# A change to a kernel

A Trainium2 kernel in raw Bass. Each change is traced through the code before it is run; then its result is given, and at the end why.

## The inputs

From the reference program:

~~~python
kernel_name = 'mk_audio_tower_d1_tok_audfeat512_r4_428c8b'
~~~

The reference program's inputs, by name, type and shape:

~~~text
x: float32 [16, 512, 128]
L0_tok_W0: float32 [128, 1024]
L0_tok_b0: float32 [128]
L0_tok_pos0: float32 [1, 127, 128]
L0_tok_W1: float32 [128, 2048]
L0_tok_b1: float32 [128]
L0_tok_pos1: float32 [1, 63, 128]
L0_tok_W2: float32 [128, 4096]
L0_tok_b2: float32 [128]
L0_tok_pos2: float32 [1, 31, 128]
L0_tok_scale_emb: float32 [3, 128]
L0_attn_w_qkv: float32 [384, 128]
L0_attn_w_agg: float32 [128, 128]
L0_attn_b_agg: float32 [128]
L0_ffn_expert_weights: float32 [1024, 2]
L0_ffn_expert_indices: int32 [1024, 2]
L0_ffn_w1: float32 [8, 128, 512]
L0_ffn_w2: float32 [8, 512, 128]
~~~

## The kernel

This version passes the check below. Parts that the changes do not touch are left out, as marked.

~~~python
from contextlib import ExitStack
import concourse.bass as bass
from concourse import mybir
F32 = mybir.dt.float32
F32R = mybir.dt.float32r
I32 = mybir.dt.int32
U32 = mybir.dt.uint32
ALU = mybir.AluOpType
ACT = mybir.ActivationFunctionType
AX_X = mybir.AxisListType.X
P = 128
BATCH, CTX = 16, 512
PATCHES = (8, 16, 32)
N_SCALE = tuple((CTX - p) // (p // 2) + 1 for p in PATCHES)
N_AT = (0, N_SCALE[0], N_SCALE[0] + N_SCALE[1])
N = sum(N_SCALE)
N0 = 104
N1 = N - N0
TILE_N = (N0, N1)
NE = N + 1
NB = -(-N // 32)
TAPS = sum(PATCHES)
TAP_AT = (0, PATCHES[0], PATCHES[0] + PATCHES[1])
GROUP = 8
GROUPS = BATCH // GROUP
HEADS, DH = 8, 16
HALF = HEADS // 2
EPS = 1e-5
PHASES = 4
T_FFN, TOP_K, EXPERTS, FFN = 1024, 2, 8, 512
FC = FFN // P
N_TILES = T_FFN * TOP_K // P + EXPERTS - 1
FFN_B = -(-T_FFN // N)
FJ = 2 * FFN_B
COLS = FJ * TOP_K
def ffn_rows(b, t):
    return max(0, min(TILE_N[t], T_FFN - N * b - N0 * t))
FFN_TILES = [(b, t) for b in range(FFN_B) for t in range(2) if ffn_rows(b, t)]
def table(b, t):
    return FFN_B * t + b
ROW = 132
# ... lines 42 to 48 stand in the diff
assert TILES_BEFORE[-1] == N_TILES
WT_PARTS = ((0, 4), (4, 8), (8, 16), (16, 24), (24, 32), (32, 40), (40, 48), (48, 56))
X_SUBS = (2, 2)
X_PARTS = (tuple((0, 0, ph, ph + 1) for ph in range(PHASES))
           + tuple((g, sub, ph, ph + 2) for g, sub in ((0, 1), (1, 0), (1, 1)) for ph in (0, 2)))
def unit(scale, g, b0, nb):
    return scale, g, ((0, N_SCALE[scale], b0, nb),)
UNITS = (unit(0, 0, 0, 4), unit(1, 0, 0, 4), unit(2, 0, 0, 8), unit(0, 0, 4, 4), unit(1, 0, 4, 4),
         unit(0, 1, 0, 4), unit(1, 1, 0, 8), unit(2, 1, 0, 8), unit(0, 1, 4, 4))
FIRST = 3
UNIT_AT = {0: 0, 1: 127, 2: 190}
PLAN = {-2: (0, 3, 11, 0, 0, 0), -1: (0, 4, 6, 0, 12, 12), 0: (16, 8, 0, 0, 7, 8), 1: (0, 5, 4, 0, 9, 6), 2: (0, 5, 5, 0, 9, 5),
        3: (0, 4, 5, 0, 16, 10), 4: (0, 8, 8, 0, 14, 6), 5: (0, 8, 8, 0, 12, 6), 6: (0, 5, 4, 0, 9, 6)}
PLACES = 6
MAX_ROW = (1, 3)
FIRST_ZEROS = 13
LAST_ZEROS = (3, 3)
FIRSTS = (0, 1, 2, 0)
SECOND = (1, 2, 0, 1)
C_IDENT, C_TRI, C_ONES, C_IOTA = 0, P, 2 * P, 3 * P
C_THR = C_IOTA + COLS * EXPERTS
C_LT = C_THR + P
C_TILE = C_LT + 64
C_IDS = C_TILE + N_TILES * EXPERTS
C_SEL = C_IDS + COLS
C_FREE = C_SEL + 2 * P
C_END = C_FREE + 1
def piece_cols(piece):
    return piece[1] * piece[3]
FIRST_TAPS = (0, 1, 4, 5, 2, 3, 6, 7)
def steps_of(u):
    scale, g, pieces = UNITS[u]
    if u == 0:
        return [(u, k, i, c) for k in range(3) for c in FIRST_TAPS for i in range(len(pieces))]
    ks = (0, 1, 2) if u < FIRST else (0, 2, 1)
    return [(u, k, i, c) for i in range(len(pieces)) for k in ks for c in range(PATCHES[scale])]
LEFT = [s for u in range(FIRST, len(UNITS)) for s in steps_of(u)]
def unit_ends():
    ends, at = {}, 0
    for c in sorted(PLAN):
        for half in range(2):
            much = sum(PLAN[c][3:] if half else PLAN[c][:3])
            for s in LEFT[at:at + much]:
                if s == steps_of(s[0])[-1]:
                    assert s is LEFT[at + much - 1], (c, half, s)
                    ends[(c, half)] = s[0]
            at += much
    assert at == len(LEFT), (at, len(LEFT))
    return ends
UNIT_ENDS = unit_ends()
def units_for(b):
    return 1 + max(u for u, (scale, g, pieces) in enumerate(UNITS)
                   if any(GROUP * g + p[2] <= b < GROUP * g + p[2] + p[3] for p in pieces))
def x_parts_for(g, piece, taps):
    first, n, b0, nb = piece
    size = GROUP // X_SUBS[g]
    subs = range(b0 // size, (b0 + nb - 1) // size + 1)
    phases = {c % PHASES for c in taps}
    return 1 + max(m for m, (gg, sub, p0, p1) in enumerate(X_PARTS)
                   if gg == g and sub in subs and phases & set(range(p0, p1)))
def build(nc, x0, x1, wt, pos, bias, wqkv, wagg, bagg, consts, ew, ei, w1, w2, z0, out):
    with ExitStack() as ctx:
        def sb(name, shape, dt=F32):
            return ctx.enter_context(nc.sbuf_tensor(name, shape, dt))
        def sem(name):
            return ctx.enter_context(nc.semaphore(name))
        x_of = (x0, x1)
        bias_sb = sb("bias_sb", [P, 6])
        comb = sb("comb", [P, N])
        wqkv_sb = sb("wqkv_sb", [P, 3, P])
        wagg_sb = sb("wagg_sb", [P, P])
        bagg_sb = sb("bagg_sb", [P, P])
        c_sb = sb("c_sb", [P, C_END])
        ident_r = sb("ident_r", [P, P], F32R)
        hT = sb("hT", [P, GROUPS, GROUP, N])
        h_sb = sb("h_sb", [P, 2, P])
        hb = sb("hb", [P, 4, 2, P])
        stats = sb("stats", [P, 2, 6])
        mv = sb("mv", [P, 2, 2])
        var_eps = sb("var_eps", [P, 2])
# ... lines 129 to 164 left out
        zs = sb("zs", [P, ROUND, ROW])
# ... lines 166 to 199 left out
        w2_sb = sb("w2_sb", [P, EXPERTS, FC, P])
        w1_now = sb("w1_now", [P, ROUND, FFN])
        w2_now = sb("w2_now", [P, ROUND, FC, P])
        hidT = sb("hidT", [P, ROUND, FC, P])
        zsT = sb("zsT", [P, ROUND, P])
        y_sb = sb("y_sb", [P, 2, ROUND, P])
        nmaxT = sb("nmaxT", [P, NE], F32R)
        sel_r = sb("sel_r", [P, 2, P], F32R)
        s_ps = ctx.enter_context(nc.psum_tensor("s_ps", [P, 4, 512], F32))
        m_ps = ctx.enter_context(nc.psum_tensor("m_ps", [P, 3, 512], F32))
        e_ps = ctx.enter_context(nc.psum_tensor("e_ps", [P, 512], F32))
# ... lines 211 to 265 left out
        w1_ready, w2_ready, hid_done, hidT_ready = sem("w1_ready"), sem("w2_ready"), sem("hid_done"), sem("hidT_ready")
# ... lines 267 to 272 left out
        def _(sp):
# ... lines 274 to 336 left out
            def load_zs(n):
# ... lines 338 to 341 left out
                sp.dma_start(zs[:, 0:ROUND_TILES[n], :],
                             z_dram[TILES_BEFORE[n] * P:TILES_BEFORE[n + 1] * P, :].rearrange("(i p) d -> p i d", p=P)
                             ).then_inc(zs_in, 16)
            for c in range(-1, BATCH + 1):
# ... lines 346 to 356 left out
                if 0 <= n < ROUNDS - 2:
# ... lines 358 to 365 left out
            for i in range(2):
                sp.wait_ge(y_out[i], 16 * sum(ROUND_TILES[i::2]))
                sp.wait_ge(stored[i], 32 * len([b for b in range(FFN_B, BATCH) if b % 2 == i]))
        @block.gpsimd
        def _(pool):
# ... lines 371 to 429 left out
            def scatter_y(n, i):
                if not (0 <= n < ROUNDS and i < ROUND_TILES[n]):
                    return
                if n == ROUNDS - 1:
# ... lines 434 to 438 left out
                if i:
                    pool.wait_ge(y_out[n % 2], 16 * (sum(ROUND_TILES[n % 2:n:2]) + i))
                elif n:
                    pool.wait_ge(y_out[(n - 1) % 2], 16 * sum(ROUND_TILES[(n - 1) % 2:n:2]))
# ... lines 443 to 448 left out
            def fetch_w1(n, lo, hi):
                if not 0 <= n < ROUNDS:
                    return
                for i in range(lo, min(hi, ROUND_TILES[n])):
                    e = pool.value_load(te_i[0:1, TILES_BEFORE[n] + i:TILES_BEFORE[n] + i + 1],
                                        min_val=0, max_val=EXPERTS - 1)
                    if n:
                        pool.wait_ge(hid_done, TILES_BEFORE[n - 1] + i + 1)
                    g.tensor_copy(w1_now[:, i, :],
                                  w1_sb[:, bass.ds(e, 1), :].rearrange("p a f -> p (a f)")).then_inc(w1_ready, 1)
            def fetch_w2(n):
                if not 0 <= n < ROUNDS:
                    return
                for i in range(ROUND_TILES[n]):
# ... lines 463 to 468 left out
            for c in range(-2, BATCH):
                n, b = c - E0, c - 2
                if n == 0:
                    pool.wait_ge(w1_in, 16 * EXPERTS // 2)
                    pool.wait_ge(tok_done, len(UNITS))
                    fetch_w1(0, 0, ROUND)
# ... lines 475 to 496 left out
                if 0 < n <= ROUNDS and paced:
# ... lines 498 to 507 left out
                if n >= 0:
                    fetch_w1(n + 1, 2, ROUND)
                if 0 < n <= ROUNDS and paced:
# ... lines 511 to 518 left out
        def _(act):
# ... lines 520 to 556 left out
                s.copy(o_raw[:].rearrange("p r j i -> p r (j i)")[:, :, 0:N],
                       m_ps[:, 0, 0:2 * N].rearrange("p (r n) -> p r n", r=2)).then_inc(o_raw_ready, 1)
            def weigh_y(n):
                if not 0 <= n < ROUNDS - 1:
                    return
                act.wait_ge(y_done, n + 1)
                if n >= 2:
                    act.wait_ge(y_out[n % 2], 16 * sum(ROUND_TILES[n % 2:n:2]))
                act.wait_ge(slot_w_ready, n + 1)
                for i in range(ROUND_TILES[n]):
                    at = TILES_BEFORE[n] + i
                    s.activation(y_sb[:, n % 2, i, :], e_ps[:, i * P:(i + 1) * P], ACT.Copy,
                                 scale=slot_w[:, at:at + 1]).then_inc(y_ready, 1)
            def last_y(i):
                n, at = ROUNDS - 1, TILES_BEFORE[ROUNDS - 1] + i
                act.wait_ge(y_done, ROUNDS)
                if i == 0:
                    act.wait_ge(y_out[n % 2], 16 * sum(ROUND_TILES[n % 2:n:2]))
                    act.wait_ge(slot_w_ready, n + 1)
                s.activation(y_sb[:, n % 2, i, :], e_ps[:, i * P:(i + 1) * P], ACT.Copy,
                             scale=slot_w[:, at:at + 1]).then_inc(y_last, 1)
            def last_exps(b):
                act.wait_ge(w1_ready, N_TILES)
                for i, (banks, f, blk) in enumerate(zip(SECOND, (0, 0, 1, 1), (0, 1, 0, 1))):
                    n = TILE_N[blk]
                    if i == 2:
                        o_raw_copy(b - 1)
                    act.wait_ge(s2_done, 2 * b + i + 1)
                    s.activation(last_probs[0:n, blk, 2 * f:2 * f + 2].rearrange("p t u n -> p t (u n)"),
                                 pair_of(banks)[0:n, :, 0:2 * NE], ACT.Exp, scale=DH ** -0.5).then_inc(probs_ready, 1)
            def gelu(n, i):
                if not (0 <= n < ROUNDS and i < ROUND_TILES[n]):
                    return
                act.wait_ge(hid_done, TILES_BEFORE[n] + i + 1)
                s.activation(hidT[:, i].rearrange("p c s -> p (c s)"), e_ps[:] if i % 2 else m_ps[:, 1, :],
                             ACT.Gelu).then_inc(hidT_ready, 1)
            def load_table(func):
                s.activation(warm[func][:], c_sb[:, C_ONES:C_ONES + 1], func)
            def hi_w(n):
                lo, hi = WT_PARTS[n]
                act.wait_ge(wt_in[n], 16)
                s.copy(w_hi[:, lo:hi], w_raw[:, lo:hi]).then_inc(w_hi_ready, 1)
            def hi_x(m):
                g, sub, p0, p1 = X_PARTS[m]
                act.wait_ge(x_in[m], 16)
                s.copy(x_hi[g][:, sub, p0:p1], x_raw[g][:, sub, p0:p1]).then_inc(x_hi_ready, 1)
            def counts_copy():
                act.wait_ge(counted, 2)
                s.copy(counts[:].rearrange("p a c e -> p (a c e)"),
                       s_ps[:, 3, 0:2 * COLS * EXPERTS]).then_inc(counts_ready, 1)
            for m in range(2):
                lo, hi = WT_PARTS[m]
                s.dma_start(w_raw[:, lo:hi], wt[:, lo:hi]).then_inc(wt_in[m], 16)
            hi_w(0)
            hi_x(0)
            hi_x(1)
            hi_w(1)
            hi_x(2)
            hi_x(3)
            hi_w(2)
            hi_w(3)
            hi_x(4)
            hi_x(5)
            hi_w(4)
            hi_w(5)
            hi_w(6)
            hi_w(7)
            counts_copy()
            act.wait_ge(consts_in, 16)
            load_table(ACT.Exp)
            act.wait_ge(pads_set, 1)
            for c in range(-2, BATCH):
                n = c - E0
                experts = 0 <= n < ROUNDS
                if c == BATCH - 1:
                    half_nmaxT_copy(c)
                    last_exps(c)
                    continue
                if experts:
                    load_table(ACT.Gelu)
# ... lines 637 to 648 stand in the diff
                    gelu(n, 0)
                gelu(n, 1)
                gelu(n, 2)
                if experts:
                    load_table(ACT.Exp)
                elif 0 <= c + 1 < BATCH:
                    qk_high(c + 1)
                if not experts and c + 2 < BATCH:
                    h_copy(c + 2)
                if c == -1:
                    place_first()
                if c == -2:
                    hi_x(6)
                    hi_x(7)
                if c == 0:
                    hi_x(8)
                    hi_x(9)
                if 0 <= c < BATCH:
                    exps(c, 0)
                if n == ROUNDS - 1:
                    last_y(0)
                if 0 <= c < BATCH:
                    exps(c, 1)
                if n == ROUNDS - 1:
                    last_y(1)
            act.wait_ge(h1_ready, BATCH + 1)
            s.dma_start(out[BATCH - 1][N0:N, :], h1[0:N1, (BATCH - 1) % 2, 1, :]).then_inc(stored[(BATCH - 1) % 2], 16)
        @block.vector
        def _(dve):
            v = nc.vector
            v.memset(m_ps[:], 0.0).then_inc(psum_set, 1)
            def hT_evac(u):
                scale, g, pieces = UNITS[u]
                bank = s_ps[:, u] if u <= FIRST else e_ps
                dve.wait_ge(tok_done, u + 1)
                at = 0
                for i, (first, n, b0, nb) in enumerate(pieces):
                    a = UNIT_AT[scale] + first
                    size = GROUP // X_SUBS[g]
                    subs = max(1, nb // size)
                    ps = bank[:, at:at + n * nb].rearrange("p (s n b) -> p s b n", s=subs, n=n)
                    at += n * nb
                    ins = v.tensor_tensor(
                        hT[:, g, b0:b0 + nb, a:a + n].rearrange("p (s b) n -> p s b n", s=subs), ps,
                        comb[:, a:a + n].unsqueeze(1).unsqueeze(1).to_broadcast([P, subs, nb // subs, n]),
                        ALU.add)
                ins.then_inc(hT_ready, 1)
            def lo_w(n):
                lo, hi = WT_PARTS[n]
                dve.wait_ge(w_hi_ready, n + 1)
                v.tensor_tensor(w_lo[:, lo:hi], w_raw[:, lo:hi], w_hi[:, lo:hi].bitcast(F32),
                                ALU.subtract).then_inc(w_lo_ready, 1)
            def lo_x(m):
                g, sub, p0, p1 = X_PARTS[m]
                dve.wait_ge(x_hi_ready, m + 1)
                v.tensor_tensor(x_lo[g][:, sub, p0:p1], x_raw[g][:, sub, p0:p1],
                                x_hi[g][:, sub, p0:p1].bitcast(F32), ALU.subtract).then_inc(x_lo_ready, 1)
            steps = [0]
            def link(ins):
                steps[0] += 1
                ins.then_inc(route, 1)
                dve.wait_ge(route, steps[0])
            def prepare_consts():
                dve.wait_ge(consts_in, 16)
                v.tensor_copy(ident_r[:], ident).then_inc(consts_r, 1)
            def prepare_comb():
                dve.wait_ge(small_in, 32)
                for i in range(3):
                    cs = comb[:, N_AT[i]:N_AT[i] + N_SCALE[i]]
                    v.tensor_scalar(cs, cs, bias_sb[:, i:i + 1], bias_sb[:, 3 + i:4 + i], ALU.add,
                                    ALU.add).then_inc(comb_ready, 1)
                for a in ahead:
                    v.memset(a[:, 0:16, :], 0.0).then_inc(comb_ready, 1)
                dve.wait_ge(comb_ready, 5)
            def route_onehot():
                dve.wait_ge(idx_in, 16)
                link(v.tensor_copy(ei_f[:], ei_sb[:].rearrange("p j k -> p (j k)")))
                v.tensor_tensor(onehot[:], ei_f[:].unsqueeze(2).to_broadcast([P, COLS, EXPERTS]),
                                c_sb[:, C_IOTA:C_IOTA + COLS * EXPERTS].rearrange("p (c e) -> p c e", e=EXPERTS),
                                ALU.is_equal).then_inc(onehot_ready, 1)
            def route_ahead():
                dve.wait_ge(counts_ready, 1)
                link(v.tensor_copy(ahead[0][:, 16:], counts[:, 0]))
                at = 0
                for d in (1, 2, 4, 8, 16):
                    link(v.tensor_tensor(ahead[1 - at][:, 16:], ahead[at][:, 16:],
                                         ahead[at][:, 16 - d:16 + COLS - d], ALU.add))
                    at = 1 - at
            def route_tiles():
                total = ahead[1][:, 15 + COLS, :]
                link(v.tensor_tensor(cmp_t[:], total.unsqueeze(2).to_broadcast([P, EXPERTS, 16]),
                                     c_sb[:, C_THR:C_THR + P].rearrange("p (e m) -> p e m", m=16), ALU.is_gt))
                link(v.tensor_reduce(tiles_e[:], cmp_t[:], AX_X, ALU.add))
                link(v.tensor_tensor(lt_t[:], tiles_e[:].unsqueeze(1).to_broadcast([P, EXPERTS, EXPERTS]),
                                     c_sb[:, C_LT:C_LT + 64].rearrange("p (e f) -> p e f", f=EXPERTS), ALU.mult))
                link(v.tensor_reduce(base_e[:], lt_t[:], AX_X, ALU.add))
            def route_ends():
                link(v.tensor_tensor(end_e[:], base_e[:], tiles_e[:], ALU.add))
                link(v.tensor_scalar(base_s[:], base_e[:], float(P), None, ALU.mult))
            def route_pairs():
                dve.wait_ge(ew_in, 16)
                ids = c_sb[:, C_IDS:C_IDS + COLS].rearrange("p (j k) -> p j k", k=TOP_K)
                e = ei_f[:].rearrange("p (j k) -> p j k", k=TOP_K)
                v.tensor_copy(ids_t[:], ids)
                link(v.tensor_tensor(same[:], e[:, :, 0], e[:, :, 1], ALU.is_equal))
                v.tensor_scalar(same_id[:], same[:], NO_TOKEN, None, ALU.mult)
                link(v.tensor_tensor(same_w[:], same[:], ew_sb[:, :, 1], ALU.mult))
                v.tensor_tensor(ew_sb[:, :, 0], ew_sb[:, :, 0], same_w[:], ALU.add)
# ... lines 757 to 888 left out
            def zsT_evac(n):
                if not 0 <= n < ROUNDS:
                    return
                m = ROUND_TILES[n]
# ... lines 893 to 920 left out
            for c in range(-2, BATCH + 1):
# ... lines 922 to 934 left out
                if 0 < n < ROUNDS:
# ... lines 936 to 953 left out
                if c - 1 >= 0 and not 0 < n < ROUNDS:
# ... lines 955 to 982 left out
        def _(pe):
            def tok(u, k, i, c):
# ... lines 985 to 1007 left out
                mm = pe.matmul(dst, w_part[:, t, :], src,
                               start=((u, k, i, c) == at_piece[0]), stop=((u, k, i, c) == at_piece[-1]))
                if (u, k, i, c) == steps_of(u)[-1]:
                    mm.then_inc(tok_done, 1)
# ... lines 1012 to 1034 left out
            def h_turn(b):
# ... lines 1036 to 1039 left out
                if 0 <= n < ROUNDS:
                    pe.wait_ge(hidT_ready, TILES_BEFORE[n] + (ROUND_TILES[n] - 1) // 2 * 2 + 1)
# ... lines 1042 to 1048 left out
            def project_qk(b):
# ... lines 1050 to 1054 left out
                for w in range(2):
                    mm = pe.matmul(m_ps[:, 0, w * N:(w + 1) * N], wqkv_sb[:, w, :], zT[:], start=True, stop=True)
                mm.then_inc(qk_done, 1)
# ... lines 1058 to 1062 left out
            def four(dst, a, b, blk, u, start, stop, heads=range(HALF)):
                n = TILE_N[blk]
                for i, t in enumerate(heads):
                    rs = slice(32 * t, 32 * t + 32)
                    mm = pe.matmul(dst[0:n, i, u * NE:(u + 1) * NE], a[rs, u, N0 * blk:N0 * blk + n],
                                   b[rs, u, :], start=start, stop=stop)
                return mm
            def s1(b, blk):
# ... lines 1071 to 1078 left out
                for u in range(2):
                    four(s_ps, q_hi(b), k_a(b), blk, u, True, False)
                    mm = four(s_ps, q_lo(b), k_b(b), blk, u, False, True)
                mm.then_inc(s1_done, 1)
            def s1_pair(b, i):
# ... lines 1084 to 1095 left out
                for u in range(2):
                    four(dst, q_hi(b), k_a(b), blk, u, True, False, heads)
                    mm = four(dst, q_lo(b), k_b(b), blk, u, False, True, heads)
                mm.then_inc(s1_done, 1)
            def place_pair(b, f):
                pe.wait_ge(max_ready, 4 * b + 2 + 2 * f)
                if f == 0:
                    pe.wait_ge(y_last, ROUND_TILES[-1])
                for blk in range(2):
                    n = TILE_N[blk]
                    w = N0 if blk == 0 else NE - N0
                    mm = pe.matmul(e_ps[64 * f:64 * f + 64, N0 * blk:N0 * blk + w],
                                   nmax[0:n, blk, 2 * f:2 * f + 2].rearrange("p t r -> p (t r)").bitcast(F32),
                                   ident[0:n, 0:w], start=True, stop=True)
                mm.then_inc(max_placed, 1)
# ... lines 1111 to 1120 left out
            def s2_pair_maxima(b, i):
# ... lines 1122 to 1124 left out
                    pe.wait_ge(nmaxT_ready, 1)
                else:
                    pe.wait_ge(max_half, 1)
                pe.wait_ge(consts_r, 2)
                for u in range(2):
                    for t in range(2):
                        rs = slice(32 * (2 * f + t), 32 * (2 * f + t) + 32)
                        mm = pe.matmul(dst[0:n, t, u * NE:(u + 1) * NE], sel_r[rs, u, 0:n], nmaxT[rs, :],
                                       start=False, stop=(u == 1))
                mm.then_inc(s2_done, 1)
            def place_max(b):
                pe.wait_ge(max_ready, b * 4 + 4)
                pe.wait_ge(zT_ready, b + 2)
                for blk in range(2):
                    n = TILE_N[blk]
                    w = N0 if blk == 0 else NE - N0
                    mm = pe.matmul(m_ps[:, 2, N0 * blk:N0 * blk + w], nmax[0:n, blk].rearrange("p t r -> p (t r)"),
                                   ident_r[0:n, 0:w], start=True, stop=True)
                mm.then_inc(max_placed, 1)
            def s2(b, blk):
                if blk == 0:
                    pe.wait_ge(max_ready, 4 * b + 4)
                else:
                    pe.wait_ge(probs_ready, 4 * b + 2)
                for u in range(2):
                    four(s_ps, k_a(b), q_hi(b), blk, u, u == 0, False)
                pe.wait_ge(max_in, b + 1)
                for u in range(2):
                    mm = four(s_ps, k_b(b), q_max, blk, u, False, u == 1)
                mm.then_inc(s2_done, 1)
            def pv(b, rs=range(2)):
                pe.wait_ge(probs_ready, b * 4 + 4)
                pe.wait_ge(v_ready, b + 2)
                if b:
                    pe.wait_ge(h1_ready, b)
                for r in rs:
                    for blk in range(2):
                        n = TILE_N[blk]
                        for t in range(HALF):
                            mm = pe.matmul(m_ps[32 * t:32 * t + 32, 0, r * N:(r + 1) * N],
                                           v_aug[0:n, b % 2, blk, HALF * r + t, :],
                                           probs[0:n, blk, t, r, 0:N], start=(blk == 0), stop=(blk == 1))
                if rs[-1] == 1:
                    mm.then_inc(pv_done, 1)
            def last_pv(b, blk):
                pe.wait_ge(probs_ready, b * 4 + 3 + blk)
                if blk == 0:
                    pe.wait_ge(v_ready, b + 1)
                    pe.wait_ge(pads_set, 3)
                n = TILE_N[blk]
                for r in range(2):
                    for t in range(HALF):
                        mm = pe.matmul(m_ps[32 * t:32 * t + 32, r, 0:N], v_aug[0:n, b % 2, blk, HALF * r + t, :],
                                       last_probs[0:n, blk, t, r, 0:N], start=(blk == 0), stop=(blk == 1))
                    if blk:
                        mm.then_inc(pv_done, 1)
            def aggregate(b):
                pe.wait_ge(oT_ready, b + 1)
                bank = agg_bank(b)
                if b + 1 < BATCH - 1:
                    pe.wait_ge(qk_lo_ready, b + 3)
                else:
                    pe.wait_ge(max_half, 1)
                    pe.wait_ge(nmaxT_ready, 1)
                pe.matmul(bank[0:N0, 0:P], o_T[:, 0:N0], wagg_sb[:], start=True, stop=True)
                pe.matmul(bank[0:N1, P:2 * P], o_T[:, N0:N], wagg_sb[:], start=True, stop=True).then_inc(agg_done, 1)
            def last_aggregate(b):
                pe.wait_ge(oT_ready, b + 1)
                pe.wait_ge(probs_ready, 4 * b + 4)
                pe.matmul(s_ps[0:N0, 0, 0:P], o_T[:, 0:N0], wagg_sb[:], start=True, stop=True).then_inc(agg_done, 1)
                pe.matmul(s_ps[0:N1, 1, 0:P], o_T[:, N0:N], wagg_sb[:], start=True, stop=True).then_inc(agg_done, 1)
            def zs_turn(n):
                if not 0 <= n < ROUNDS:
                    return
                pe.wait_ge(zs_in, 16 * (n + 1))
                if n:
                    pe.wait_ge(hidT_ready, TILES_BEFORE[n - 1] + 2)
                else:
                    pe.wait_ge(hT_ready, len(UNITS))
                    pe.wait_ge(w2_in, 16 * EXPERTS // 2)
# ... lines 1205 to 1211 stand in the diff
                pe.wait_ge(w1_ready, TILES_BEFORE[n] + i + 1)
                if i == 0:
                    pe.wait_ge(h_ready, min(E0 + n + 2, BATCH))
                elif i == 1:
                    if n:
# ... lines 1217 to 1226 stand in the diff
                for i in range(lo, min(hi, ROUND_TILES[n])):
                    pe.wait_ge(w2_ready, TILES_BEFORE[n] + i + 1)
                    if i == 0:
                        pe.wait_ge(hidT_ready, TILES_BEFORE[n + 1])
                        pe.wait_ge(zsT_ready, min(n + 2, ROUNDS))
                    for c in range(FC):
                        mm = pe.matmul(e_ps[:, i * P:(i + 1) * P], hidT[:, i, c, :],
                                       w2_now[:, i, c, :],
                                       start=(c == 0), stop=(c == FC - 1))
                    if i == ROUND_TILES[n] - 1:
                        mm.then_inc(y_done, 1)
            pe.wait_ge(zero_set, 1)
            for _ in range(FIRST_ZEROS):
                pe.matmul(e_ps[:, 0:P], zero[:], zero[:], start=True, stop=True)
            for u in range(FIRST):
                for s in steps_of(u):
                    if s[3] == 0 or u == 0:
                        tok_waits(*s)
                        if u == 2 and s[1:3] == (2, 0):
                            pe.wait_ge(consts_in, 16)
                            pe.wait_ge(onehot_ready, 1)
                            oh, cols = onehot[:].rearrange("p c e -> p (c e)"), COLS * EXPERTS
                            for i, at in enumerate((C_ONES, C_TRI)):
                                pe.matmul(s_ps[:, 3, i * cols:(i + 1) * cols], c_sb[:, at:at + P], oh,
                                          start=True, stop=True).then_inc(counted, 1)
                    tok(*s)
            pe.wait_ge(consts_r, 1)
            pe.wait_ge(psum_set, 1)
            pe.wait_ge(wqkv_in, 16)
            pe.wait_ge(agg_in, 32)
            def last_cycle(b):
                for i in range(3):
                    s1_pair(b, i)
                pv(b - 1, range(0, 1))
                s1_pair(b, 3)
                place_pair(b, 0)
                s2_pair_products(b, 0)
                s2_pair_maxima(b, 0)
                s2_pair_products(b, 1)
                s2_pair_maxima(b, 1)
                pv(b - 1, range(1, 2))
                place_pair(b, 1)
                s2_pair_products(b, 2)
                s2_pair_maxima(b, 2)
                s2_pair_products(b, 3)
                s2_pair_maxima(b, 3)
                keep(LAST_ZEROS[0], probs_ready, 4 * b + 2)
                last_pv(b, 0)
                last_pv(b, 1)
                aggregate(b - 1)
                keep(LAST_ZEROS[1], probs_ready, 4 * b + 4)
                last_aggregate(b)
            for c in range(-2, BATCH):
                if c == BATCH - 1:
                    last_cycle(c)
                    continue
                n = c - E0
                here, ahead1, ahead2, behind = 0 <= c < BATCH, 0 <= c + 1 < BATCH, c + 2 < BATCH, c - 1 >= 0
                p0, p1, p2, pm, p3, p4 = PLAN.get(c, (0, 0, 0, 0, 0, 0))
                if here:
                    s1(c, 0)
                if ahead1 and n <= 0:
                    z_turn(c + 1)
                if behind:
# ... lines 1291 to 1296 stand in the diff
                if here:
                    s1(c, 1)
                if ahead1:
                    project_qk(c + 1)
                if n == 0:
                    hidden(n, 0)
                hidden(n, 1)
                hidden(n, 2)
                if ahead2 and n < 0:
                    h_turn(c + 2)
                tok_some(p1)
                if here:
                    place_max(c)
                tok_some(p2)
                if n >= 0:
                    zs_turn(n + 1)
                tok_some(pm)
                if here:
                    s2(c, 0)
                if ahead2 and n >= 0:
                    h_turn(c + 2)
                tok_some(p3)
                down(n, 0, 2)
                if behind and n > 0:
                    aggregate(c - 1)
                if here:
                    s2(c, 1)
                if behind and n <= 0:
                    aggregate(c - 1)
                if ahead1:
                    project_v(c + 1)
                if n < ROUNDS - 1:
# ... lines 1329 to 1335 stand in the diff
    c[:, C_TRI:C_TRI + P] = np.triu(np.ones((P, P)), 1)
    c[:, C_ONES:C_ONES + P] = 1.0
    c[:, C_IOTA:C_IOTA + COLS * EXPERTS] = np.tile(np.arange(EXPERTS), COLS)
    c[:, C_THR:C_THR + P] = np.tile(np.arange(16) * P, EXPERTS)
    c[:, C_LT:C_LT + 64] = np.tril(np.ones((EXPERTS, EXPERTS)), -1).reshape(-1)
    c[:, C_TILE:C_TILE + N_TILES * EXPERTS] = np.repeat(np.arange(N_TILES), EXPERTS)
    for b, t in FFN_TILES:
        token = N * b + N0 * t + np.arange(P)
        for k in range(TOP_K):
            c[:, C_IDS + table(b, t) * TOP_K + k] = token
    c[:, C_FREE] = FFN_B * N + np.arange(P)
    for t in range(HALF):
        for u in range(2):
            c[32 * t + MAX_ROW[u], C_SEL + P * u:C_SEL + P * (u + 1)] = 1.0
    return c
def by_table(np, a, rest):
    out = np.full((P, FJ, TOP_K), rest, a.dtype)
    for b, t in FFN_TILES:
        n, at = ffn_rows(b, t), N * b + N0 * t
        out[0:n, table(b, t)] = a[at:at + n]
    return out
def free_slots(np):
    rows = np.zeros((N_TILES * P, ROW), np.float32)
    rows[:, ID] = NO_TOKEN
    return rows
def kernel(**inputs):
    import numpy as np
    import concourse.bacc as bacc
    from concourse.bass_utils import run_bass_kernel_spmd
    a = {k: np.asarray(v) for k, v in inputs.items()}
    xt = a["x"].transpose(2, 0, 1).reshape(P, GROUPS, GROUP, CTX)
    arrays = {
        **{f"x{g}": xt[:, g].reshape(P, X_SUBS[g], GROUP // X_SUBS[g], CTX // PHASES, PHASES).transpose(0, 1, 4, 3, 2)
           for g in range(GROUPS)},
        "wt": np.concatenate([a[f"L0_tok_W{i}"].reshape(P, p, P).transpose(2, 1, 0)
                              for i, p in enumerate(PATCHES)], axis=1),
        "pos": np.concatenate([a[f"L0_tok_pos{i}"][0] for i in range(3)], axis=0).T,
        "bias": np.stack([a[f"L0_tok_b{i}"] for i in range(3)]
                         + [a["L0_tok_scale_emb"][i] for i in range(3)], axis=1),
        "wqkv": a["L0_attn_w_qkv"].T.reshape(P, 3, P),
        "wagg": a["L0_attn_w_agg"].T.reshape(2, HALF, DH, P).transpose(1, 0, 2, 3).reshape(P, P),
        "bagg": np.broadcast_to(a["L0_attn_b_agg"][None, :], (P, P)),
        "consts": constants(np),
        "ew": by_table(np, a["L0_ffn_expert_weights"], 0),
        "ei": by_table(np, a["L0_ffn_expert_indices"], EXPERTS),
        "w1": a["L0_ffn_w1"],
        "w2": a["L0_ffn_w2"],
        "z0": free_slots(np),
    }
    arrays = {k: np.ascontiguousarray(v) for k, v in arrays.items()}
    nc = bacc.Bacc("TRN2", target_bir_lowering=False, num_devices=1)
    aps = [nc.dram_tensor(k, v.shape, mybir.dt.from_np(v.dtype), kind="ExternalInput").ap() for k, v in arrays.items()]
    out = nc.dram_tensor("out", (BATCH, N, P), F32, kind="ExternalOutput").ap()
    build(nc, *aps, out)
    r = run_bass_kernel_spmd(nc, [arrays], core_ids=[0])
    return r.results[0]["out"]
~~~

## The check

Each version is built for the chip and then run in the instruction-level simulator with its race detector on. The run must end, and the outputs must be finite and agree with the reference within bounds. A version can fail by a data race, a semaphore race, a deadlock, NaN or inf, wrong values, a read of memory that it has not written, or a refusal by the build. The simulator fills memory that was never written with NaN and refuses most reads of bytes that still belong to an earlier tile.

## Change 1, to the kernel above

~~~diff
--- before.py
+++ after.py
@@ -42,7 +42,7 @@
 ID, WEIGHT = P, P + 1
 NO_TOKEN = 4096.0
 E0 = 7
-ROUND_TILES = (3, 3, 3, 3, 3, 3, 3, 2)
+ROUND_TILES = (2, 3, 3, 3, 3, 3, 3, 3)
 ROUNDS = len(ROUND_TILES)
 ROUND = max(ROUND_TILES)
 TILES_BEFORE = [sum(ROUND_TILES[:n]) for n in range(ROUNDS + 1)]
@@ -637,12 +637,12 @@
                 weigh_y(n - 1)
                 if n <= 0 <= c + 1:
                     zT_copy(c + 1)
-                if n > 0:
-                    gelu(n, 0)
                 if c - 1 >= 0:
                     o_raw_copy(c - 1)
                 if n > 0 and c + 1 < BATCH:
                     zT_copy(c + 1)
+                if n > 0:
+                    gelu(n, 0)
                 if n >= 0:
                     qk_high(c + 1)
                 if n == 0:
@@ -1205,7 +1205,7 @@
                 for i in range(ROUND_TILES[n]):
                     mm = pe.transpose(e_ps[:, i * P:(i + 1) * P], zs[:, i, 0:P], ident)
                 mm.then_inc(zs_turned, 1)
-            def hidden(n, i):
+            def hidden(n, i, c0=0, c1=FC):
                 if not (0 <= n < ROUNDS and i < ROUND_TILES[n]):
                     return
                 pe.wait_ge(zsT_ready, n + 1)
@@ -1217,10 +1217,11 @@
                         pe.wait_ge(y_ready, TILES_BEFORE[n])
                 else:
                     pe.wait_ge(hidT_ready, TILES_BEFORE[n] + i - 1)
-                for c in range(FC):
+                for c in range(c0, c1):
                     mm = pe.matmul((e_ps if i % 2 else m_ps[:, 1])[:, c * P:(c + 1) * P],
                                    w1_now[:, i, c * P:(c + 1) * P], zsT[:, i, :], start=True, stop=True)
-                mm.then_inc(hid_done, 1)
+                if c1 == FC:
+                    mm.then_inc(hid_done, 1)
             def down(n, lo, hi):
                 if not 0 <= n < ROUNDS:
                     return
@@ -1291,6 +1292,8 @@
                     pv(c - 1)
                 if ahead1 and n > 0:
                     z_turn(c + 1)
+                if n > 0:
+                    hidden(n, 0, FC - 1, FC)
                 if n == 0:
                     zs_turn(0)
                 tok_some(p0)
@@ -1329,7 +1332,7 @@
                     down(n, 2, ROUND)
                 tok_some(p4)
                 if n >= 0:
-                    hidden(n + 1, 0)
+                    hidden(n + 1, 0, 0, FC - 1)
 def constants(np):
     c = np.zeros((P, C_END), np.float32)
     c[:, C_IDENT:C_IDENT + P] = np.eye(P)
~~~

### Trace

1. The diff, hunk by hunk.
 - Line 45: `ROUND_TILES` goes from (3,…,3,2) to (2,3,…,3). TILES_BEFORE, every count built from it, and the shape of the first and last rounds change.
 - ACT loop: `gelu(n, 0)` moves behind `o_raw_copy(c - 1)` and `zT_copy(c + 1)`. It reads m_ps bank 1, writes hidT[:, 0], waits on hid_done and increments hidT_ready.
 - `hidden` gains c0, c1. Bank m_ps[:, 1] or e_ps is written in parts, and hid_done rises only when c1 == FC.
 - PE loop: `hidden(n, 0, FC - 1, FC)` is added after `z_turn(c + 1)` for n > 0.
 - PE loop end: `hidden(n + 1, 0, 0, FC - 1)` replaces the whole call.

2. Counts. N_TILES = 1024*2/128 + 8 - 1 = 23. The new tuple sums to 2 + 7*3 = 23, so `assert TILES_BEFORE[-1] == N_TILES` holds. ROUNDS = 8 and ROUND = 3 are unchanged, so no buffer changes size. TILES_BEFORE = 0, 2, 5, 8, 11, 14, 17, 20, 23. Before it was 0, 3, 6, …, 21, 23.

3. Split of hidden tile 0. FC = 4. In cycle c with n = 0, `hidden(1, 0, 0, 3)` writes columns 0 to 383 of m_ps bank 1. In the next cycle `hidden(1, 0, 3, 4)` writes 384 to 511 and increments hid_done. Does each column get its product exactly once? Round 0 uses the full call `hidden(n, 0)` under `if n == 0`. Rounds 1 to 7 get the first three chunks at the end of cycle n - 1 and the fourth in cycle n. For n = 7, `hidden(8, 0, 0, 3)` returns through the range guard. Each chunk is its own start=True, stop=True product. A start clears written-bits over the bank and not data, as the Trainium skill's PSUM page says, and no chunk accumulates. The split gives correct numbers.

4. Is the GELU protected against reading a half-written bank? `gelu(n, 0)` waits for hid_done >= TILES_BEFORE[n] + 1. For n = 1 that is 3. Round 0 gives two increments, and the third comes with the matmul of chunk 3. Matmuls complete in program order per the Trainium skill's TensorE page, so the first three chunks have landed too. This closes.

5. Does the split create a cycle between ACT and PE? On PE the order is pv(c - 1), z_turn(c + 1), chunk 3. ACT's o_raw_copy(c - 1) presumably needs pv, and zT_copy needs z_turn; both precede chunk 3 on PE. ACT now runs both copies before gelu, the same order as PE. The body of z_turn is left out, so its bank cannot be checked here. `place_max` waits for zT_ready before it writes m_ps[:, 2], which suggests bank 2.

6. First round with two tiles. PE: `hidden(0, 2)` returns. `down(0, 0, 2)` runs i = 0, 1, and at i == ROUND_TILES[0] - 1 = 1 increments y_done. `down(0, 2, 3)` has range(2, 2) and is empty. `hidT_ready >= TILES_BEFORE[1] = 2` is met by gelu(0, 0) and gelu(0, 1). `zs_turn(1)` waits for hidT_ready >= 0 + 2, which is met.

7. Pool at the growth from two to three tiles. `fetch_w1(1, 2, ROUND)` waits for hid_done >= TILES_BEFORE[0] + 3 = 3, and round 0 gives only two. The third is chunk 3 of hidden(1, 0), in the next PE cycle. That chunk waits for w1_ready >= 3, given by the copy of tile 0 of round 1, whose wait is hid_done >= 1. So the Pool stalls longer, until PE reaches chunk 3. Whether something PE needs sits behind this on Pool depends on fetch_w2 and scatter_y calls in lines 475 to 507, which are left out. The step stays open and is not used as the finding. For later rounds, `fetch_w1(2, i)` waits for 2 + i + 1, which is exactly tile i of round 1.

8. A middle round, n = 4 (c = 11). `down(4, 0, 2)` covers tiles 0 and 1. Then `if n < ROUNDS - 1: down(n, 2, ROUND)` covers tile 2 and increments y_done to 5. weigh_y(4) waits for y_done >= 5 and gives three y_ready increments. `hidden(5, 1)` waits for y_ready >= TILES_BEFORE[5] = 14, the sum of rounds 0 to 4. The middle works.

9. The last round, n = 7 at c = 14, now has three tiles. Who does the down product of tile 2? PE runs `down(n, 0, 2)`: range(0, min(2, 3)) = 0, 1. The other call stands under `if n < ROUNDS - 1:`, and 7 < 7 is false. Cycle c = 15 goes to `last_cycle(c)` and continues; its printed body has no down call. So tile 2 of round 7 never gets its product.

10. Consequence for y_done. `if i == ROUND_TILES[n] - 1: mm.then_inc(y_done, 1)` needs i == 2, and i reaches only 1. Rounds 0 to 6 give seven increments, so y_done stays at 7. In the earlier version ROUND_TILES[7] was 2 and i = 1 fired it.

11. Who waits for 8? ACT at c = 14 runs `last_y(0)` under `if n == ROUNDS - 1`, whose first wait is `act.wait_ge(y_done, ROUNDS)`, 8. It is never met, so the ACT queue stops before exps(14, 1). PE `s2_pair`, `pv` and `last_pv` wait for probs_ready, and `place_pair(b, 0)` waits for y_last, which stays 0. PE stops as well.

12. Independent second fault. Even with y_done met, the ACT loop calls only last_y(0) and last_y(1), giving two y_last increments. `pe.wait_ge(y_last, ROUND_TILES[-1])` now asks for 3. No printed line gives a third; lines of DVE are left out. SP's final `y_out` wait also counts all tiles of each parity, including the unproduced one.

13. Weighing. The split of hidden is sound on the printed lines, and the Pool stall in step 7 is only possible trouble. The missing down product for tile 2 of round 7 is certain on every schedule: y_done ends at 7 where ACT requires 8. Nothing printed before c = 14 shows a race or a bad value. The forecast is a deadlock at the last expert round.

Verdict before the run: it deadlocks (chance of passing: 3 in 100).

### Result

The version deadlocked.

~~~text
DeadlockException: Deadlock detected!
simulate(): machine quiescent with 43 timeline(s) still parked — deadlock:
  core 0 I-1478: parked on SemWait { wait: SyncWait { sync_type: semaphore, id: 198, ant_name: Some("y_last"), wait_mode: sem_ge_imm, wait_value: Some(1), wait_reg: None }, receive_overhead_ns: 8 }
  core 0 I-1886: parked on SemWait { wait: SyncWait { sync_type: semaphore, id: 196, ant_name: Some("y_done"), wait_mode: sem_ge_imm, wait_value: Some(8), wait_reg: None }, receive_overhead_ns: 4 }
  core 0 I-2673: parked on SemWait { wait: SyncWait { sync_type: semaphore, id: 157, ant_name: Some("s1_done"), wait_mode: sem_ge_imm, wait_value: Some(31), wait_reg: None }, receive_overhead_ns: 7 }
  core 0 I-305: parked on SemWait { wait: SyncWait { sync_type: semaphore, id: 171, ant_name: Some("h1_ready"), wait_mode: sem_ge_imm, wait_value: Some(15), wait_reg: None }, receive_overhead_ns: 0 }
  core 0 I-5279: parked on SemWait { wait: SyncWait { sync_type: semaphore, id: 163, ant_name: Some("probs_ready"), wait_mode: sem_ge_imm, wait_value: Some(59), wait_reg: None }, receive_overhead_ns: 29 }
[cut]
~~~

## Trying a fix

Steps 9 to 12 name it: the new `ROUND_TILES` starves ACT's `y_done` wait for 8. The `y_last` wait for 1 is likely Pool's. Both the third product and a third `last_y` are needed; producing tile 2 beside tiles 0 and 1 keeps the old signalling point.

~~~diff
--- before.py
+++ after.py
@@ -671,5 +671,6 @@
                     exps(c, 1)
                 if n == ROUNDS - 1:
-                    last_y(1)
+                    for i in range(1, ROUND_TILES[-1]):
+                        last_y(i)
             act.wait_ge(h1_ready, BATCH + 1)
             s.dma_start(out[BATCH - 1][N0:N, :], h1[0:N1, (BATCH - 1) % 2, 1, :]).then_inc(stored[(BATCH - 1) % 2], 16)
@@ -1320,5 +1321,5 @@
                     h_turn(c + 2)
                 tok_some(p3)
-                down(n, 0, 2)
+                down(n, 0, ROUND if n == ROUNDS - 1 else 2)
                 if behind and n > 0:
                     aggregate(c - 1)
~~~

In round 7 `down` now reaches i = 2, so `y_done` becomes 8, and three `last_y` calls meet the `y_last` wait for 3 before `place_pair` overwrites `e_ps`. No buffer grows. The open risk is Pool: its left-out calls must scatter tile 2 of round 7, or SP's final `y_out` wait stalls. The guard in `scatter_y` suggests that they do, so passing is more likely than not. Chance of passing: 72 in 100.

The patched version passed the check.

The run confirms that `down` for tile 2 and a third `last_y` let the program end with right values; the patched version was not run on a chip. It cures the fault and gives up no part of the change; the only waits that it adds are those inside the two functions, on `w2_ready` for tile 2 in `down` and on `y_done` in `last_y(2)`. The two hunks were not tested apart. That Pool scatters tile 2 was a guess at left-out lines, which the pass bears out. Restoring the final 2 in `ROUND_TILES`, not run, would give up the short first round.

## Why change 1 failed

The rule comes from the code: a semaphore reaches only what its increments add up to, so a size table and the calls written for its entries must agree. In the passing kernel the final entry 2 in `ROUND_TILES` made both two-tile forms complete. A chip would hang too (not run): no instruction supplies the missing increment, and the Trainium skill's page on debugging hangs lists unsatisfiable semaphore waits as a cause.

The trace in hindsight. The forecast of a deadlock was right, and steps 9 to 11 decided it. Step 12's second fault is real in the code, though the failing run stopped before showing it; the patched version mends it as well. The failing run came to a wait that stands after `weigh_y(6)`, so the Pool stall left open in step 7 and the PE and ACT order in step 5 did not block earlier rounds. Step 5 leaned on left-out lines of `z_turn`, `zT_copy` and `o_raw_copy`, step 7 on left-out Pool lines, and step 12 on left-out DVE lines. Step 11 names `s2_pair`, which no printed line defines; the body of `s2_pair_products` is left out. The probs_ready waits of `pv`, `last_pv` and `s2` can be read, which leaves the finding unchanged.

To carry over. When a change alters entries of a per-round size table, run each round whose entry changed by hand and check that every guarded or fixed-index call still covers all tiles, above all the one that carries the increment.
